# A change to a kernel

A Trainium2 kernel in raw Bass. Each change is traced through the code before it is run; then its result is given, and at the end why.

## The inputs

The reference program's inputs, by name, type and shape:

~~~text
L0_attn_x: float32 [1, 2048, 128]
L0_attn_Wq: float32 [128, 128]
L0_attn_Wk: float32 [128, 128]
L0_attn_Wv: float32 [128, 128]
L0_attn_Wo: float32 [128, 128]
L0_ffn_router_w: float32 [8, 128]
L0_ffn_gate_w: float32 [8, 352, 128]
L0_ffn_up_w: float32 [8, 352, 128]
L0_ffn_down_w: float32 [8, 128, 352]
L1_attn_w_qkv: float32 [128, 3072]
L1_attn_w_conv: float32 [16, 1, 13, 1]
L1_attn_w_fc: float32 [1024, 128]
L1_attn_b_fc: float32 [128]
L1_ffn_gate_w: float32 [8, 128]
L1_ffn_wg: float32 [8, 64, 128]
L1_ffn_wu: float32 [8, 64, 128]
L1_ffn_wd: float32 [8, 128, 64]
L1_ffn_sg: float32 [64, 128]
L1_ffn_su: float32 [64, 128]
L1_ffn_sd: float32 [128, 64]
~~~

## The kernel

This version passes the check below. Parts that the changes do not touch are left out, as marked.

~~~python
from contextlib import ExitStack
import concourse.bass as bass
from concourse import mybir
ALU = mybir.AluOpType
ACT = mybir.ActivationFunctionType
AX = mybir.AxisListType.X
F32 = mybir.dt.float32
BF16 = mybir.dt.bfloat16
I32 = mybir.dt.int32
NT = 16
NS = 32
NTS = 23
class Queues:
# ... lines 14 to 22 left out
    def op(self, engine, fn, waits=(), s=None, by=1):
        token = None
        if s is not None:
            self.sem(s)
            self.count[s] += by
            token = (s, self.count[s])
        self.lists[engine].append((fn, [w for w in waits if w is not None], s, by))
        return token
    def pe(self, fn, w=(), s=None):
        return self.op("tensor", fn, w, s)
    def dve(self, fn, w=(), s=None):
        return self.op("vector", fn, w, s)
    def act(self, fn, w=(), s=None):
        return self.op("scalar", fn, w, s)
    def pool(self, fn, w=(), s=None):
        return self.op("gpsimd", fn, w, s)
    def dma(self, out, in_, w=(), s=None, eng="sync"):
        return self.op(eng, lambda e: e.dma_start(out, in_), w, s, 16)
    def emit(self, engine, e):
        seen = {}
        for fn, waits, s, by in self.lists[engine]:
            for name, value in waits:
                if seen.get(name, 0) < value:
                    e.wait_ge(self.sems[name], value)
                    seen[name] = value
            ins = fn(e)
            if s is not None and ins is not None:
                ins.then_inc(self.sems[s], by)
def build(nc, t, out, STOP=99):
    with ExitStack() as ctx:
        q = Queues(nc, ctx)
# ... lines 54 to 61 stand in the diff
        XN = sb("XN", 2048)
        XNT = sb("XNT", 2048)
        RA = sb("RA", 16384)
        RB = sb("RB", 8192)
        RC = sb("RC", NS * 8 * 18 + 16)
        RD = sb("RD", 4096)
        RE = sb("RE", 4096)
        RP = sb("RP", 6144)
        ident = sb("ident", 128)
        identb = sb("identb", 128, dt=BF16)
        wqk = sb("wqk", 256)
        wv = sb("wv", 128)
        wo = sb("wo", 128)
        mask = sb("mask", 128)
        st = sb("st", 16 * 6)
        mv = sb("mv", 32)
        sd = sb("sd", 16)
        rs = sb("rs", 16)
        nt = sb("nt", 16)
# ... lines 81 to 89 stand in the diff
        EID = sb("EID", NTS + 1, parts=1, dt=I32)[:, 0:NTS]
        Xv = X[:, :].rearrange("p (c d) -> p c d", d=128)
        XNv = XN[:, :].rearrange("p (c d) -> p c d", d=128)
        XNTv = XNT[:, :].rearrange("p (c d) -> p c d", d=128)
        ld_x = [q.dma(Xv[:, 4 * g:4 * g + 4, :],
                      t["x"].rearrange("(c p) d -> p c d", p=128)[:, 4 * g:4 * g + 4, :], s=f"ldx{g}")
                for g in range(4)]
        ld_id = q.dma(ident[:, :], t["ident"], s="ldid")
        ld_w = q.dma(wqk[:, :], t["wqk"], s="ldw")
        ld_w = q.dma(wv[:, :], t["wv"], s="ldw")
        ld_w = q.dma(wo[:, :], t["wo"], s="ldw")
        ld_w = q.dma(mask[:, :], t["mask"], s="ldw")
# ... lines 102 to 104 left out
        ld_s0 = q.dma(RP[:, 0:1536], t["stack"], s="lds")
# ... lines 106 to 112 left out
        ld_c = q.dma(cst[:, :], t["cst"], s="ldr")
        def layernorm_stats(c, w):
            a = q.dve(lambda e: e.bn_stats(st[:, 6 * c:6 * c + 6], Xv[:, c, :]), w, s="bn")
            return q.dve(lambda e: e.bn_aggr(mv[:, 2 * c:2 * c + 2], st[:, 6 * c:6 * c + 6]), [a], s="bn")
        def layernorm_scale(a, b, w):
            v = mv[:, :].rearrange("p (c two) -> p c two", two=2)
            x1 = q.dve(lambda e: e.tensor_scalar(sd[:, a:b], v[:, a:b, 1], 1e-5, None, ALU.add), w, s="va")
            x2 = q.act(lambda e: e.activation(sd[:, a:b], sd[:, a:b], ACT.Sqrt), [x1], s="sq")
            return q.dve(lambda e: e.reciprocal(rs[:, a:b], sd[:, a:b]), [x2], s="rs")
        def newton_steps(a, b, w):
            v = mv[:, :].rearrange("p (c two) -> p c two", two=2)
            x, y, u = sd[:, a:b], rs[:, a:b], nt[:, a:b]
            k = q.dve(lambda e: e.tensor_scalar(x, v[:, a:b, 1], 1e-5, None, ALU.add), w, s="nw")
            yield k
            k = q.dve(lambda e: e.tensor_scalar(y.bitcast(I32), x.bitcast(I32), -0.5, float(0x5f3759df),
                                                ALU.mult, ALU.add), [k], s="nw")
            yield k
            for _ in range(3):
                k = q.dve(lambda e: e.scalar_tensor_tensor(u, y, -0.5, x, ALU.mult, ALU.mult), [k], s="nw")
                yield k
                k = q.dve(lambda e: e.tensor_tensor(u, u, y, ALU.mult), [k], s="nw")
# ... lines 134 to 141 stand in the diff
        KBv = RA[:, :].bitcast(BF16).rearrange("p (r s k) -> p r s k", r=8, s=NS)
        QT = RB[:, :].bitcast(BF16).rearrange("p (r n) -> p r n", r=8)
        OT = RD[:, :].rearrange("p (i n) -> p i n", i=2)
        zr = q.pool(lambda e: e.memset(zero[:, :], 0.0), s="zr")
        z_vb = q.pool(lambda e: e.memset(RC[:, :], 0.0), [zr], s="zvb")
        o0 = q.pool(lambda e: e.memset(VB[0:64, :, :, 8:9], 1.0), [z_vb], s="zvb")
        o1 = q.pool(lambda e: e.memset(VB[64:128, :, :, 17:18], 1.0), [z_vb], s="zvb")
        z_kb = []
        for half, lo in ((0, 64), (64, 0)):
            for r in range(8):
# ... lines 152 to 160 stand in the diff
        qkc = [None] * 16
        vev = [None] * 4
        ssq = [None] * 16
        sqs = [None] * 16
        nq3 = [None] * 4
        SQ = [RP[:, 0:256], RP[:, 256:512]]
        def norm0(g):
            c4 = range(4 * g, 4 * g + 4)
            stats = [layernorm_stats(c, [ld_x[g]]) for c in c4]
            sc = layernorm_scale(4 * g, 4 * g + 4, [stats[-1]])
            for c in c4:
                xn[c] = layernorm_apply(c, [sc])
        def turn0(c):
            b = PS[c % 2]
            tpa[c] = q.pe(lambda e: e.transpose(b[:, 0:128], XNv[:, c, :], ident[:, :]),
                          [xn[c], ld_id, ev[c - 2] if c >= 2 else None], s="tp")
            ev[c] = q.act(lambda e: e.activation(XNTv[:, c, :], b[:, 0:128], ACT.Copy), [tpa[c]], s="ev")
        def project0(c):
            b2 = PS[2 + c % 2]
# ... lines 180 to 189 left out
            for sl in range(2):
                for half in range(2):
                    col = 64 * (2 * (c % 4) + sl)
# ... lines 193 to 210 left out
        tk_done = [None] * 16
        sd_done, qn_done = [None] * 16, [None] * 16
# ... lines 213 to 241 left out
        def stack_turn(c):
# ... lines 243 to 258 left out
            k1 = q.act(lambda e: e.activation(KBv[64:128, :, 2 * c:2 * c + 2, 64:128], kv[64:128], ACT.Copy),
# ... lines 260 to 263 left out
        units = [(i, s) for i in range(2) for s in range(NS)]
        exp_done, m_dve, m_pool, pv_done = {}, {}, {}, {}
# ... lines 266 to 268 left out
        def scores(n):
            i, s = units[n]
            bb = [PS[2 * (n % 2)], PS[2 * (n % 2) + 1]]
            lo = lo_col(s)
# ... lines 273 to 300 left out
        def pv(n):
# ... lines 302 to 304 left out
            lo = lo_col(s)
# ... lines 306 to 349 left out
        def turn_out(c):
# ... lines 351 to 353 left out
            for i in range(2):
                tp = q.pe(lambda e, i=i: e.transpose(b[:, 128 * i:128 * i + 128],
# ... lines 356 to 359 left out
            on_done[c] = q.dve(lambda e: e.tensor_tensor(
                XNv[:, c, :].rearrange("p (r z d) -> p r z d", r=8, z=2),
                v[:, :, 0:18].rearrange("p r (z k) -> p r z k", z=2)[:, :, :, 0:8],
                RDN[k].rearrange("p (r z) -> p r z", z=2).unsqueeze(3).to_broadcast([128, 8, 2, 8]), ALU.mult),
                [rd], s="onn")
        def turn_heads(c):
            b = out_banks(c)[1]
            tpn_done[c] = q.pe(lambda e: e.transpose(b[:, 0:128], XNv[:, c, :], ident[:, :]),
                               [on_done[c], x1[c - 1] if 0 < c <= 12 else None, *kb_done[15]], s="tpn")
            otn[c] = q.act(lambda e: e.activation(OTN[c % 4], b[:, 0:128], ACT.Copy), [tpn_done[c]], s="otn")
        def output(c):
            b = out_banks(c)[1]
            mm = q.pe(lambda e: e.matmul(b[:, 128:256], OTN[c % 4], wo[:, :], start=True, stop=True),
                      [otn[c]], s="mwo")
            x1[c] = q.dve(lambda e: e.tensor_tensor(Xv[:, c, :], b[:, 128:256], Xv[:, c, :], ALU.add), [mm], s="x1")
            st1[c] = layernorm_stats(c, [x1[c]])
            if c % 4 == 3:
                later.append(norms(c // 4))
        def norms(g):
# ... lines 379 to 385 stand in the diff
            while steps and later:
                if next(later[0], "end") == "end":
                    later.pop(0)
                steps -= 1
# ... lines 390 to 396 stand in the diff
                lg_free[:] = [tv1[c]]
# ... lines 398 to 403 stand in the diff
        LAG = 3
        for n in range(len(units) + LAG):
            if n < len(units):
                i, s = units[n]
                scores(n)
                if i == 0 and s % 2 == 0 and s < 12:
# ... lines 410 to 415 stand in the diff
                    ready += [4 * g + k for k in range(4)]
            if n % 2 == 0:
                if turned:
                    output(turned.pop(0))
                if routed:
                    route(routed.pop(0))
                if ready and ready[0] < 12:
                    c = ready.pop(0)
                    turn_out(c)
                    turned.append(c)
            else:
                if turned:
                    turn_heads(turned[0])
                if normed:
                    routed.append(normed.pop(0))
# ... lines 431 to 449 left out
            route(c)
        for c in normed[:-4]:
            turn_norm(c)
            route(c)
        for c in range(12, 16):
            turn_norm(c)
# ... lines 456 to 484 stand in the diff
            val, mx, m2 = F[:, 64:192], F[:, 192:208], F[:, 208:224]
            TT, PD, EB = F[:, 224:352], F[:, 352:360], F[:, 360:376]
            EN, BA = EB[:, 0:8], EB[:, 8:16]
            pi, ei = POS[:, :], EID[:, :]
            ev8 = F[0:1, 376:376 + 8 * NTS]
            onesb = tri[:, 128:256]
            lg = PS[6][:, 384:512].rearrange("p (c e) -> p c e", e=8)
            w8 = cst[:, 0:8].unsqueeze(1).to_broadcast([128, 16, 8])
            def b16(v):
                return v.unsqueeze(2).to_broadcast([128, 16, 8])
# ... lines 495 to 517 left out
            ch(lambda e: e.tensor_reduce(PD, big, AX, ALU.add))
            ch(lambda e: e.tensor_tensor(val.rearrange("p (k e) -> p k e", e=8),
                                         PD.unsqueeze(1).to_broadcast([128, 16, 8]),
                                         cst[:, 192:320].rearrange("p (k e) -> p k e", e=8), ALU.mult))
            ch(lambda e: e.tensor_reduce(EB, val.rearrange("p (k e) -> p k e", e=8), AX, ALU.add))
            ch(lambda e: e.tensor_tensor(e3(TT), e3(PS[3][:, 0:128]), BA.unsqueeze(1).to_broadcast([128, 16, 8]),
                                         ALU.add), [pm])
            ch(lambda e: e.tensor_tensor(TT, TT, OH, ALU.mult))
            ch(lambda e: e.tensor_reduce(mx, e3(TT), AX, ALU.add))
            pos = ch(lambda e: e.tensor_copy(pi, mx))
            ev3 = ev8.rearrange("p (t e) -> p t e", e=8)
            ch(lambda e: e.tensor_tensor(ev3, EN[0:1, :].unsqueeze(1).to_broadcast([1, NTS, 8]),
                                         cst[0:1, 8:8 + NTS].unsqueeze(2).to_broadcast([1, NTS, 8]), ALU.is_le))
            ch(lambda e: e.tensor_reduce(F[0:1, 880:880 + NTS], ev3, AX, ALU.add))
            eid = ch(lambda e: e.tensor_scalar(ei, F[0:1, 880:880 + NTS], 7.0, None, ALU.min))
# ... lines 533 to 553 stand in the diff
                    loads(0)
                if n % 4 == 0 and g + 1 < (NTS + 3) // 4:
                    loads(g + 1)
                b = PS[0]
# ... lines 558 to 565 stand in the diff
                q.pe(lambda e: e.matmul(bg[:, 0:352], XT[n % 2], GU[:, bass.ds(regs[n], 1), 0:352], start=True, stop=True),
                     [xe[n], ld_gu, hh.get(n - 2), chain[0]])
                gu[n] = q.pe(lambda e: e.matmul(bu[:, 0:352], XT[n % 2], GU[:, bass.ds(regs[n], 1), 352:704],
                                                start=True, stop=True), s="gu")
                sg[n] = q.act(lambda e: e.activation(SG[n % 2], bg[:, 0:352], ACT.Silu), [gu[n], hh.get(n - 2)], s="sg")
                hh[n] = q.dve(lambda e: e.tensor_tensor(H[n % 2][:, 0:352], SG[n % 2], bu[:, 0:352], ALU.mult),
                              [sg[n], hz[1], ht.get(n - 2)], s="hh")
            def down(n):
                b, b2 = PS[6], PS[7]
                for k in range(3):
                    ht[n] = q.pe(lambda e, k=k: e.transpose(b[:, 128 * k:128 * k + 128],
                                                            H[n % 2][:, 128 * k:128 * k + 128], ident[:, :]),
                                 [hh[n], he.get(n - 1), x1[15]], s="ht")
                he[n] = q.dve(lambda e: e.tensor_copy(HT[n % 2], b[:, 0:384]), [ht[n], dd.get(n - 2)], s="he")
            def down2(n):
                b2 = PS[7]
                for k in range(3):
                    dd[n] = q.pe(lambda e, k=k: e.matmul(b2[:, 0:128], HT[n % 2][:, 128 * k:128 * k + 128],
# ... lines 584 to 595 stand in the diff
                if 1 <= n <= NTS:
                    up(n - 1)
                if 2 <= n <= NTS + 1:
                    down(n - 2)
# ... lines 600 to 632 stand in the diff
            AT = [RA[:, 9728 + 512 * k:10240 + 512 * k] for k in range(3)]
            CT = RA[:, 0:8192].rearrange("p (c n) -> p c n", c=4)
# ... lines 635 to 641 stand in the diff
            AZ, T1, T2, T3 = (F[:, 768 + 128 * k:896 + 128 * k] for k in range(4))
            AV = F[:, 1280:1536]
            sc2 = F[:, 1568:1600]
            AXT = sm[:, 0:512]
            ZT = sm[0:64, 512:1024]
            e2 = F[:, 1600:1728]
# ... lines 648 to 675 stand in the diff
                return v.unsqueeze(2).to_broadcast([128, 4, 32])
# ... lines 677 to 683 stand in the diff
            k1 = q.dve(lambda e: e.transpose(aT, a_), [k1], s="p0")
            k1 = q.dve(lambda e: e.tensor_reduce(sc2[:, 12:16], c3(a_), AX, ALU.add), [k1], s="p0")
            k1 = q.dve(lambda e: e.tensor_reduce(sc2[:, 16:20], c3(aT), AX, ALU.add), [k1], s="p0")
            k1 = q.dve(lambda e: e.tensor_reduce(sc2[:, 20:22], sc2[:, 12:20].rearrange("p (z c) -> p z c", z=2),
                                                 AX, ALU.max), [k1], s="p0")
            inits = [k1]
            def start_sums():
                q.pe(lambda e: e.transpose(PS[7][0:1, 128:256], sc2[:, 20:21], ident[:, :]), [inits[0]])
                m = q.pe(lambda e: e.transpose(PS[7][0:1, 256:384], sc2[:, 21:22], ident[:, :]), s="p0p")
                k1 = q.dve(lambda e: e.tensor_reduce(sc2[0:1, 22:24], PS[7][0:1, 128:384].rearrange(
                    "p (z c) -> p z c", z=2), AX, ALU.max), [m], s="p0")
                k1 = q.dve(lambda e: e.tensor_tensor(sc2[0:1, 24:25], sc2[0:1, 22:23], sc2[0:1, 23:24], ALU.mult),
                           [k1], s="p0")
                inits[0] = q.dve(lambda e: e.reciprocal(sc2[0:1, 25:26], sc2[0:1, 24:25]), [k1], s="p0")
            def start_z():
                m = q.pe(lambda e: e.matmul(PS[7][:, 384:385], ones_row, sc2[0:1, 25:26], start=True, stop=True),
                         [inits[0], ld_c], s="p0p")
                k1 = q.dve(lambda e: e.tensor_copy(sc2[:, 26:27], PS[7][:, 384:385]), [m], s="p0")
                k1 = q.dve(lambda e: e.tensor_scalar(ZZ[0][:, 0:128], aT, sc2[:, 26:27], None, ALU.mult), [k1], s="p0")
# ... lines 703 to 714 left out
            def pinv_stages():
                yield from (start_sums, start_z)
                for it in range(6):
# ... lines 718 to 723 left out
                    def st2():
                        m = heads_mm(0, AZ, T1, zs)
                        zs[0] = q.dve(lambda e: e.scalar_tensor_tensor(c3(T2), eye, 15.0, c3(PS[7][:, 0:128]),
                                                                       ALU.mult, ALU.subtract), [m], s="pd")
                    def st3():
                        m = heads_mm(0, AZ, T2, zs)
                        x = q.dve(lambda e: e.scalar_tensor_tensor(c3(T1), eye, 13.0, c3(PS[7][:, 0:128]),
                                                                   ALU.mult, ALU.subtract), [m], s="pd")
                        zs[0] = q.dve(lambda e: e.tensor_scalar(T3, T1, 0.25, None, ALU.mult), [x], s="pd")
# ... lines 733 to 735 left out
                        zs[0] = q.dve(lambda e: e.transpose(z2[:, 128:256], z2[:, 0:128]), [x], s="pd")
                    yield from (st1, st2, st3, st4)
            ex, evt, axe, ave, rc = {}, {}, {}, {}, {}
            s3_, tt_, ax_ = {}, {}, {}
            sums3, rec3, nm3 = sc2[:, 27:31], sm[:, 1024:1028], sm[:, 1028:1032]
            def landmark_scores(c, gs):
# ... lines 742 to 748 stand in the diff
                    ex[c] = q.act(lambda e: e.activation(E3[c % 2], PSA[:, 0:2048], ACT.Exp, bias=nm3[:, c:c + 1],
                                                         accum_out=sums3[:, c:c + 1]), [mxx, tt_.get(c - 2)], s="ex3")
            def landmark_turn(c):
                for g in range(4):
                    for k in range(4):
                        kk = 4 * g + k
                        tt_[c] = q.pe(lambda e, g=g, k=k, kk=kk: e.transpose(
                            PS[g][:, 128 * k:128 * k + 128], E3[c % 2][:, 128 * kk:128 * kk + 128], ident[:, :]),
                            [ex[c]], s="tt3")
                    v = E3T[c % 2][:, 4 * g:4 * g + 4, :]
                    if g % 2:
                        evt[c, g] = q.act(lambda e, g=g, v=v: e.activation(
                            v, PS[g].rearrange("p (k n) -> p k n", k=4), ACT.Copy), [tt_[c], ax_.get(c - 2)], s="evt1")
                    else:
                        evt[c, g] = q.dve(lambda e, g=g, v=v: e.tensor_copy(
                            v, PS[g].rearrange("p (k n) -> p k n", k=4)), [tt_[c], ax_.get(c - 2)], s="evt0")
                rc[c] = q.dve(lambda e: e.reciprocal(rec3[:, c:c + 1], sums3[:, c:c + 1]), [ex[c]], s="rc3")
            def landmark_tokens(c, kks):
                for kk in kks:
                    ax_[c] = q.pe(lambda e, kk=kk: e.matmul(PS[4][:, 128 * c:128 * c + 128], XNv[:, kk, :],
                                                            E3T[c % 2][:, kk, :], start=kk == 0, stop=kk == 15),
                                  [evt[c, kk // 4], ave.get(c - 1)], s="ax")
                if kks[-1] == 15:
                    axe[c] = q.act(lambda e: e.activation(AXT[:, 128 * c:128 * c + 128],
                                                          PS[4][:, 128 * c:128 * c + 128], ACT.Copy), [ax_[c]], s="axe")
            def landmark_values(c):
# ... lines 775 to 782 stand in the diff
            R1_ = [sm[:, 1088 + 16 * k:1104 + 16 * k] for k in range(3)]
            rec_, e1_, at_, sb1, cv_, cte = {}, {}, {}, {}, {}, {}
            NW = 18
            tok_a = [None]
            def window(w):
                a = 116 * w if w < 17 else 1920
                lo = 0 if w == 0 else 6 if w < 17 else 58
                return a, lo, 128 if w == 17 else 122
            def token_scores(w):
                a = window(w)[0]
                m = q.pe(lambda e: e.matmul(PS[5], XNT[:, a:a + 128], A, start=True, stop=True),
                         [tok_a[0], sb1.get(w - 1)], s="s1")
# ... lines 795 to 799 left out
                k1 = q.dve(lambda e: e.tensor_reduce(m1, bv, AX, ALU.max), [m, rec_.get(w - 3)], s="d1")
                sb1[w] = q.dve(lambda e: e.tensor_tensor(dv, bv, bh(m1), ALU.subtract), [k1, at_.get(w - 3)], s="d1")
                e1_[w] = q.act(lambda e: e.activation(D1[w % 3], D1[w % 3], ACT.Exp), [sb1[w]], s="e1")
            def token_weights(w):
                dv = D1[w % 3].rearrange("p (h n) -> p h n", n=32)
                m1, r1_ = M1[w % 3], R1_[w % 3]
                k1 = q.dve(lambda e: e.tensor_reduce(m1, dv, AX, ALU.add), [e1_[w]], s="d1")
                k1 = rec_[w] = q.dve(lambda e: e.reciprocal(r1_, m1), [k1, at_.get(w - 3)], s="d1")
                at_[w] = q.pool(lambda e: e.tensor_tensor(
                    AT[w % 3].rearrange("p (h n) -> p h n", n=32), dv,
                    r1_.unsqueeze(2).to_broadcast([128, 16, 32]), ALU.mult), [k1, cv_.get(w - 3)], s="at1")
            def convolve(w):
                a, lo, hi = window(w)
                n = hi - lo
                for c in range(4):
                    for j in range(4):
# ... lines 816 to 822 stand in the diff
            main = []
            for c in range(4):
                main.append(lambda c=c: landmark_scores(c, (0, 1)))
                main.append(lambda c=c: landmark_scores(c, (2, 3)))
                if c:
                    main.append(lambda c=c: landmark_tokens(c - 1, range(0, 8)))
                    main.append(lambda c=c: landmark_tokens(c - 1, range(8, 16)))
                main.append(lambda c=c: landmark_turn(c))
                if c:
                    main.append(lambda c=c: landmark_values(c - 1))
            main.append(lambda: landmark_tokens(3, range(0, 8)))
            main.append(lambda: landmark_tokens(3, range(8, 16)))
            main.append(lambda: None)
            main.append(lambda: landmark_values(3))
            stages = list(pinv_stages())
            def windows():
# ... lines 839 to 841 left out
                for w in range(NW + 2):
                    def step(w=w):
                        if w < NW:
                            token_scores(w)
                        if 1 <= w <= NW:
                            token_weights(w - 1)
                        if w >= 2:
                            convolve(w - 2)
# ... lines 850 to 885 left out
        def ffn1(final):
            F = RP
            SG = [F[:, 512 + 576 * k:1088 + 576 * k] for k in range(2)]
            H = [F[:, 1664 + 576 * k:2240 + 576 * k] for k in range(2)]
            HT = [F[:, 2816 + 640 * k:3456 + 640 * k] for k in range(2)]
            pr, oh, p2, cw = (F[:, 4096 + 128 * k:4224 + 128 * k] for k in range(4))
            m1, m2 = F[:, 4608:4624], F[:, 4624:4640]
            later, st3, xn3, tv, lm, lgr, cwd = [], {}, {}, {}, {}, {}, {}
            def step(k=2):
                while later and k:
                    if next(later[0], "end") == "end":
                        later.pop(0)
                    else:
                        later.append(later.pop(0))
                    k -= 1
# ... lines 901 to 912 left out
            def turn_norms(g):
                while 4 * g + 3 not in xn3:
                    step(1)
                for d in range(4 * g, 4 * g + 4):
                    tp = q.pe(lambda e, d=d: e.transpose(PS[6][:, 128 * (d % 4):128 * (d % 4) + 128], XNv[:, d, :],
# ... lines 918 to 964 left out
            sg, hh, hw, ht, he, dd, x4 = ({} for _ in range(7))
# ... lines 966 to 1051 left out
        def _(e):
            q.emit("sync", e)
        @block.tensor
        def _(e):
            q.emit("tensor", e)
        @block.vector
        def _(e):
            q.emit("vector", e)
        @block.scalar
        def _(e):
            q.emit("scalar", e)
        @block.gpsimd
        def _(e):
            q.emit("gpsimd", e)
def layouts(inputs):
# ... lines 1067 to 1076 left out
    col = np.arange(64)
    kl = (p % 64)[:, None]
# ... lines 1079 to 1098 left out
                st[:, k, 0, :, 6 + 3 * r + z] = (ph == r)[:, None]
                st[:, k, 1, :, 6 + 3 * r + z] = v
    t["stack"] = st.reshape(128, 1536)
    gu = np.concatenate([a["L0_ffn_gate_w"], a["L0_ffn_up_w"]], 1)
    t["gu"] = gu.transpose(2, 0, 1).reshape(128, 8 * 704)
    dw = np.zeros((8, 384, 128), f32)
# ... lines 1105 to 1111 stand in the diff
    cst[:, 32:160] = 1
    cst[:, 160:192] = np.arange(32)[None] == (p % 32)[:, None]
    cst[:, 0:8] = 8 - np.arange(8)
# ... lines 1115 to 1121 stand in the diff
    t["bfc"] = np.broadcast_to(a["L1_attn_b_fc"][None], (128, 128))
    tz = np.zeros((128, 16, 140), f32)
    for k in range(13):
        tz[p, :, p + 12 - k] = a["L1_attn_w_conv"][:, 0, k, 0][None]
    t["tz"] = tz
    t["w3"] = np.concatenate([a["L1_ffn_wg"].reshape(512, 128).T, a["L1_ffn_wu"].reshape(512, 128).T,
                              a["L1_ffn_sg"].T, a["L1_ffn_su"].T, a["L1_ffn_gate_w"].T], 1)
    d3 = np.zeros((640, 128), f32)
# ... lines 1130 to 1132 left out
    t["tri"] = np.concatenate([np.triu(np.ones((128, 128)), 1), np.ones((128, 128))], 1).astype(f32)
    return {k: np.ascontiguousarray(v) for k, v in t.items()}
# ... lines 1135 to 1145 left out
~~~

## The check

Each version is built for the chip and then run in the instruction-level simulator with its race detector on. The run must end, and the outputs must be finite and agree with the reference within bounds. A version can fail by a data race, a semaphore race, a deadlock, NaN or inf, wrong values, a read of memory that it has not written, or a refusal by the build. The simulator fills memory that was never written with NaN and refuses most reads of bytes that still belong to an earlier tile. The race detector takes semaphore waits and drains, with what follows from them, as order. Queue order serves between TensorE's matmuls and transposes, except in the row-tile case below; on another engine it does not order a compute instruction's write after an earlier compute instruction's read, whatever the distance. It also counts as data races, when nothing orders them, two engines on one PSUM bank and 32-partition quadrant, reads included; two matmuls from different row tiles of one tiling mode into one bank and quadrant; and two Pool instructions in which different Q7 cores both read or both write the same 16 partitions, the cores being counted from each operand's start partition. A wait on an engine's compute instruction covers its earlier compute instructions. Most reads of SBUF or PSUM bytes last written under another tensor's name are refused, padding included.

## Change 1, to the kernel above

~~~diff
--- before.py
+++ after.py
@@ -54,8 +54,8 @@
         def sb(name, words, parts=128, dt=F32):
             return ctx.enter_context(nc.sbuf_tensor(name, [parts, words], dt))
         t = dict(t)
-        for name in ("xs", "ys"):
-            t[name] = nc.dram_tensor(name, (NTS * 128, 128), F32, kind="Internal").ap()
+        xs = nc.dram_tensor("xs", (NTS * 128, 129), F32, kind="Internal").ap()
+        ys = nc.dram_tensor("ys", (2048 + 128, 128), F32, kind="Internal").ap()
         PSA = ctx.enter_context(nc.psum_tensor("ps", [128, 4096], F32))
         PS = [PSA[:, 512 * i:512 * i + 512] for i in range(8)]
         X = sb("X", 2048)
@@ -81,9 +81,9 @@
         ss = RD[:, 2048:2560]
         rn = RD[:, 2560:3072]
         sm = sb("sm", 1320)
-        zero = sb("zero", 128)
+        zero = sb("zero", 129)
         rt = sb("rt", 8)
-        cst = sb("cst", 320)
+        cst = sb("cst", 340)
         tri = sb("tri", 256, dt=BF16)
         bfc = sb("bfc", 128)
         POS = sb("POS", 16, dt=I32)
@@ -134,8 +134,8 @@
                 yield k
                 k = q.dve(lambda e: e.scalar_tensor_tensor(y, u, 1.5, y, ALU.add, ALU.mult), [k], s="nw")
                 yield k
-        def layernorm_apply(c, w):
-            return q.dve(lambda e: e.tensor_scalar(XNv[:, c, :], Xv[:, c, :], mv[:, 2 * c:2 * c + 1],
+        def layernorm_apply(c, w, out=None):
+            return q.dve(lambda e: e.tensor_scalar(XNv[:, c, :] if out is None else out, Xv[:, c, :], mv[:, 2 * c:2 * c + 1],
                                                    rs[:, c:c + 1], ALU.subtract, ALU.mult), w, s="xn")
         QK = RE[:, :].rearrange("p (c f) -> p c f", c=16)
         VB = RC[:, 0:NS * 8 * 18].rearrange("p (s r f) -> p s r f", s=NS, r=8)
@@ -152,9 +152,9 @@
                 z = KBv[half:half + 64, r, :, lo:lo + 64].bitcast(F32)
                 z_kb.append(q.pool(lambda e, z=z: e.memset(z, 0.0), [o1, z_kb[-1] if r == 0 and half else None],
                                    s="zkb"))
-        xs, ys = t["xs"], t["ys"]
         xs_v = xs.rearrange("(t p) d -> p t d", p=128)
-        xs_zero = q.dma(xs_v, zero[:, :].unsqueeze(1).to_broadcast([128, NTS, 128]), [zr], s="xsz")
+        zc = q.dve(lambda e: e.tensor_copy(zero[:, 128:129], cst[:, 336:337]), [zr, ld_c], s="zc")
+        xs_zero = q.dma(xs_v, zero[:, :].unsqueeze(1).to_broadcast([128, NTS, 129]), [zc], s="xsz")
         xn = [None] * 16
         ev = [None] * 16
         tpa = [None] * 16
@@ -379,7 +379,7 @@
             for k in newton_steps(4 * g, 4 * g + 4, [st1[4 * g + 3]]):
                 yield
             for d in range(4 * g, 4 * g + 4):
-                xn1[d] = layernorm_apply(d, [k, tpn_done[d]])
+                xn1[d] = layernorm_apply(d, [k, xe_id], XE[:, d, 0:128])
                 normed.append(d)
                 yield
         def step_norms(steps):
@@ -390,7 +390,7 @@
         def turn_norm(c):
             b, col = (PS[6], 256) if c < 12 else (PS[c % 4], 0)
             w = [on_done[max(on_done)]] if c < 12 else [*(x1[k] for k in range(12, 16))]
-            tp = q.pe(lambda e: e.transpose(b[:, col:col + 128], XNv[:, c, :], ident[:, :]),
+            tp = q.pe(lambda e: e.transpose(b[:, col:col + 128], XE[:, c, 0:128], ident[:, :]),
                       [xn1[c]] + w, s="tp")
             tv1[c] = q.act(lambda e: e.activation(XNTv[:, c, :], b[:, col:col + 128], ACT.Copy), [tp], s="ev")
             if c < 12:
@@ -398,6 +398,8 @@
         def route(c):
             rmm[c] = q.pe(lambda e: e.matmul(PS[6][:, 384 + 8 * c:392 + 8 * c], XNTv[:, c, :], rt[:, :],
                                              start=True, stop=True), [tv1[c], ld_c], s="rmm")
+        XE = RE[:, 0:16 * 129].rearrange("p (c d) -> p c d", d=129)
+        xe_id = None
         on_done, tpn_done, otn, st1, xn1, tv1, rmm = ({} for _ in range(7))
         lg_free, later = [], []
         ready, turned, normed, routed = [], [], [], []
@@ -410,6 +412,8 @@
                     if 11 + s // 2 < 16:
                         stack_parts(11 + s // 2)
                     stack_turn(10 + s // 2)
+                if n == NS:
+                    xe_id = q.dve(lambda e: e.tensor_copy(XE[:, :, 128], cst[:, 320:336]), [sd_done[15], ld_c], s="zc")
             if n >= LAG:
                 g = pv(n - LAG)
                 if g is not None and units[n - LAG][0] == 1:
@@ -456,29 +460,28 @@
         for c in range(12, 16):
             route(c)
         last = x1[15]
-        ys_v = ys.rearrange("(t p) d -> p t d", p=128)
+        ys_v = ys[0:2048, :].rearrange("(c p) d -> p c d", p=128)
         GU = RA[:, 0:5632].rearrange("p (e n) -> p e n", e=8)
-        DW = RE[:, 0:3072].rearrange("p (e k n) -> p e k n", e=8, k=3)
-        ld_dw = q.dma(RE[:, 0:3072], t["dw"], [tk_done[15]], s="lddw")
+        DW = RB[:, 0:3072].rearrange("p (e k n) -> p e k n", e=8, k=3)
+        ld_dw = q.dma(RB[:, 0:3072], t["dw"], [pv_done[NS - 1]], s="lddw")
         ld_gu = q.dma(RA[:, 0:5632], t["gu"], [pv_done[NS - 1]], s="ldgu")
-        W1 = RB[:, 0:3072]
+        WV = RB[:, 7168:8192]
+        MM = [RA[:, 11264 + 2048 * k:13312 + 2048 * k].rearrange("p (j c d) -> p j c d", j=4, c=4) for k in range(2)]
         WqT = RB[0:64, 3072:5120].rearrange("p (h d) -> p h d", h=16)
         WkT = RB[0:64, 5120:7168].rearrange("p (h d) -> p h d", h=16)
         TZ = RC[:, 0:2240].rearrange("p (h n) -> p h n", h=16)
         WF = RC[0:64, 2240:4288].rearrange("p (h d) -> p h d", h=16)
-        lw = q.dma(W1, t["w1"], [pv_done[len(units) - 1]], s="ldw1")
+        lw = q.dma(WV, t["w1"], [pv_done[len(units) - 1]], s="ldw1")
         lw = q.dma(WqT, t["wqT"], [pv_done[len(units) - 1]], s="ldw1")
         lw = q.dma(WkT, t["wkT"], [pv_done[len(units) - 1]], s="ldw1")
         lt = q.dma(TZ, t["tz"], [pv_done[len(units) - 1]], s="ldt")
         lt = q.dma(WF, t["wf"], [pv_done[len(units) - 1]], s="ldt")
         lt = q.dma(bfc[:, :], t["bfc"], s="ldt")
-        tz = q.pool(lambda e: e.tensor_tensor(TZ[:, :, 6:134], TZ[:, :, 6:134],
-                                              ident[:, :].unsqueeze(1).to_broadcast([128, 16, 128]), ALU.add),
-                    [lt], s="tz")
         W3 = RD[:, 0:1160]
         D3 = RD[:, 1160:1800].rearrange("p (k n) -> p k n", k=5)
         lw3 = q.dma(W3, t["w3"], [tpn_done[15], ot_done[7]], s="ldw3")
         lw3 = q.dma(RD[:, 1160:1800], t["d3"], [tpn_done[15], ot_done[7]], s="ldw3")
+        tz_, me = [None], [None] * 4
         def ffn0(last):
             F = RP
             OH = F[:, 0:64].bitcast(BF16)
@@ -533,21 +536,36 @@
             for c in range(16):
                 scat = q.op("gpsimd", lambda e, c=c: e.indirect_dma_start(
                     out=xs, out_offset=bass.IndirectOffsetOnAxis(ap=pi[:, c:c + 1], axis=0),
-                    in_=XNv[:, c, :], in_offset=None), [pos, xs_zero], "scat", 16)
-            XS = [F[:, 1024 + 512 * k:1536 + 512 * k] for k in range(2)]
-            XT = [F[:, 2048 + 128 * k:2176 + 128 * k] for k in range(2)]
-            SG = [F[:, 2304 + 384 * k:2304 + 384 * k + 352] for k in range(2)]
-            H = [F[:, 3072 + 384 * k:3456 + 384 * k] for k in range(2)]
-            HT = [F[:, 3840 + 384 * k:4224 + 384 * k] for k in range(2)]
-            Y = [F[:, 4608 + 512 * k:5120 + 512 * k] for k in range(2)]
+                    in_=XE[:, c, :], in_offset=None), [pos, xs_zero], "scat", 16)
+            tz_[0] = q.pool(lambda e: e.tensor_tensor(TZ[:, :, 6:134], TZ[:, :, 6:134],
+                                                  ident[:, :].unsqueeze(1).to_broadcast([128, 16, 128]), ALU.add),
+                        [lt], s="tz")
+            for k in range(2):
+                for j in range(4):
+                    b = PS[(0, 1, 2, 5)[j]]
+                    for c in range(4):
+                        h = 4 * c + j
+                        lhs, rhs = (WqT, WkT) if k == 0 else (WkT, WqT)
+                        mp_ = q.pe(lambda e, b=b, c=c, h=h, lhs=lhs, rhs=rhs: e.matmul(
+                            b[:, 128 * c:128 * c + 128], lhs[:, h, :], rhs[:, h, :], start=True, stop=True),
+                            [lw, me[j], tv1[15]], s="mp2")
+                    me[j] = q.act(lambda e, b=b, j=j, k=k: e.activation(
+                        MM[k][:, j, :, :], b.rearrange("p (c d) -> p c d", c=4), ACT.Copy), [mp_], s="me")
+            XS = [F[:, 1024 + 516 * k:1540 + 516 * k].rearrange("p (t d) -> p t d", d=129) for k in range(2)]
+            XT = [F[:, 2056 + 128 * k:2184 + 128 * k] for k in range(2)]
+            SG = [F[:, 2312 + 384 * k:2312 + 384 * k + 352] for k in range(2)]
+            H = [F[:, 3080 + 384 * k:3464 + 384 * k] for k in range(2)]
+            HT = [F[:, 3848 + 384 * k:4232 + 384 * k] for k in range(2)]
+            Y = [F[:, 4616 + 128 * k:4744 + 128 * k] for k in range(4)]
+            ID = F[:, 5128:5128 + NTS].bitcast(I32)
             hz = [q.dve(lambda e, k=k: e.memset(H[k][:, 352:384], 0.0), [tk_done[15]], s="hz") for k in range(2)]
-            ld, tr, xe, gu, sg, hh, ht, he, dd, ye, yst = ({} for _ in range(11))
+            ld, tr, xe, gu, sg, hh, ht, he, dd, ye, yst, idc = ({} for _ in range(12))
             regs = {}
             def loads(g):
                 n = min(4, NTS - 4 * g)
                 k = g % 2
-                v = XS[k].rearrange("p (t d) -> p t d", d=128)
-                ld[g] = q.dma(v[:, 0:n, :], xs_v[:, 4 * g:4 * g + n, :], [scat, tr.get(4 * g - 5)], s=f"ldxs{k}")
+                ld[g] = q.dma(XS[k][:, 0:n, :], xs_v[:, 4 * g:4 * g + n, :], [scat, tr.get(4 * g - 5), idc.get(g - 2)],
+                              s=f"ldxs{k}")
             def turn(n):
                 g = n // 4
                 if n == 0:
@@ -558,8 +576,11 @@
                 def expert(e):
                     regs[n] = e.value_load(ei[0:1, n:n + 1], min_val=0, max_val=7)
                 q.pe(expert, [eid])
-                tr[n] = q.pe(lambda e: e.transpose(b[:, 0:128], XS[g % 2][:, 128 * (n % 4):128 * (n % 4) + 128],
-                                                   ident[:, :]), [ld[g], xe.get(n - 1), tv1[14]], s="trx")
+                if n % 4 == 0:
+                    m = min(4, NTS - n)
+                    idc[g] = q.dve(lambda e: e.tensor_copy(ID[:, n:n + m], XS[g % 2][:, 0:m, 128]), [ld[g]], s="idc")
+                tr[n] = q.pe(lambda e: e.transpose(b[:, 0:128], XS[g % 2][:, n % 4, 0:128],
+                                                   ident[:, :]), [ld[g], xe.get(n - 1), me[3]], s="trx")
                 xe[n] = q.act(lambda e: e.activation(XT[n % 2], b[:, 0:128], ACT.Copy), [tr[n], gu.get(n - 2)], s="xe")
             def up(n):
                 bg, bu = PS[2 + n % 2], PS[4 + n % 2]
@@ -584,12 +605,10 @@
                                                          DW[:, bass.ds(regs[n], 1), k, :], start=k == 0, stop=k == 2),
                                  [he[n], ye.get(n - 1), ld_dw], s="dd")
                 g = n // 4
-                ye[n] = q.act(lambda e: e.activation(Y[g % 2][:, 128 * (n % 4):128 * (n % 4) + 128], b2[:, 0:128], ACT.Copy),
-                              [dd[n], yst.get(g - 2)], s="ye")
-                if n % 4 == 3 or n == NTS - 1:
-                    m = n % 4 + 1
-                    yst[g] = q.dma(ys_v[:, 4 * g:4 * g + m, :],
-                                   Y[g % 2].rearrange("p (t d) -> p t d", d=128)[:, 0:m, :], [ye[n]], s=f"yst{g % 2}")
+                ye[n] = q.act(lambda e: e.activation(Y[n % 4], b2[:, 0:128], ACT.Copy), [dd[n], yst.get(n - 4)], s="ye")
+                yst[n] = q.op("gpsimd", lambda e: e.indirect_dma_start(
+                    out=ys, out_offset=bass.IndirectOffsetOnAxis(ap=ID[:, n:n + 1], axis=0),
+                    in_=Y[n % 4], in_offset=None), [ye[n], idc[g]], f"yst{n % 4}", 16)
             for n in range(NTS + 3):
                 if n < NTS:
                     turn(n)
@@ -600,33 +619,49 @@
                 if n >= 3:
                     down2(n - 3)
             warm = q.act(lambda e: e.activation(nt[:, 0:1], zero[:, 0:1], ACT.Exp), [ye[NTS - 1]], s="warm")
-            for c in range(16):
-                gat = q.op("gpsimd", lambda e, c=c: e.indirect_dma_start(
-                    out=XNv[:, c, :], out_offset=None, in_=ys,
-                    in_offset=bass.IndirectOffsetOnAxis(ap=pi[:, c:c + 1], axis=0)), [yst[5], yst[4], scat], f"gat{c}", 16)
-                x2[c] = q.dve(lambda e, c=c: e.tensor_tensor(Xv[:, c, :], Xv[:, c, :], XNv[:, c, :], ALU.add),
-                              [gat], s="x2")
-                st2 = layernorm_stats(c, [x2[c]])
-                if c % 4 == 3:
-                    for k in newton_steps(c - 3, c + 1, [st2, warm]):
-                        pass
-                    for d in range(c - 3, c + 1):
-                        xn2[d] = layernorm_apply(d, [k])
-                        xbias[d] = q.dve(lambda e, d=d: e.tensor_tensor(Xv[:, d, :], Xv[:, d, :], bfc[:, :], ALU.add),
-                                         [xn2[d], lt], s="xbias")
-                    g = c // 4
-                    for d in range(c - 3, c + 1):
-                        tp = q.pe(lambda e, d=d, g=g: e.transpose(PS[g % 2][:, 128 * (d % 4):128 * (d % 4) + 128],
-                                                                  XNv[:, d, :], ident[:, :]),
-                                  [xn2[d], tv2.get(g - 2)], s="tp")
-                    tv2[g] = q.act(lambda e, g=g: e.activation(XNT[:, 512 * g:512 * g + 512], PS[g % 2], ACT.Copy),
-                                   [tp], s="ev")
-                    xb[g] = q.dve(lambda e, g=g: e.tensor_reduce(
-                        XB[:, 8 * g:8 * g + 8], XNT[:, 512 * g:512 * g + 512].rearrange("p (m l) -> p m l", l=64),
-                        AX, ALU.add), [tv2[g]], s="xb")
+            for g in range(4):
+                gat[g] = q.dma(XNv[:, 4 * g:4 * g + 4, :], ys_v[:, 4 * g:4 * g + 4, :],
+                               [*(yst[n] for n in range(NTS - 4, NTS)), *(tpn_done[c] for c in range(16)) ], s=f"gat{g}")
+            later = []
+            def norms2(g):
+                for k in newton_steps(4 * g, 4 * g + 4, [st2[g], warm]):
+                    yield
+                f = slice(4 * g, 4 * g + 4)
+                k = q.dve(lambda e: e.scalar_tensor_tensor(
+                    nt[:, f], mv[:, :].rearrange("p (c two) -> p c two", two=2)[:, f, 0], -1.0, rs[:, f],
+                    ALU.mult, ALU.mult), [k], s="nw")
+                for d in range(4 * g, 4 * g + 4):
+                    xn2[d] = q.act(lambda e, d=d: e.activation(XNv[:, d, :], Xv[:, d, :], ACT.Identity,
+                                                               bias=nt[:, d:d + 1], scale=rs[:, d:d + 1]), [k], s="xn2")
+                    xbias[d] = q.pool(lambda e, d=d: e.tensor_tensor(Xv[:, d, :], Xv[:, d, :], bfc[:, :], ALU.add),
+                                      [xn2[d], lt], s="xbias")
+                    tp = q.pe(lambda e, d=d: e.transpose(PS[g % 2][:, 128 * (d % 4):128 * (d % 4) + 128],
+                                                         XNv[:, d, :], ident[:, :]),
+                              [xn2[d], tv2.get(g - 2)], s="tp")
+                tv2[g] = q.act(lambda e: e.activation(XNT[:, 512 * g:512 * g + 512], PS[g % 2], ACT.Copy),
+                               [tp], s="ev")
+                yield
+                xb[g] = q.dve(lambda e: e.tensor_reduce(
+                    XB[:, 8 * g:8 * g + 8], XNT[:, 512 * g:512 * g + 512].rearrange("p (m l) -> p m l", l=64),
+                    AX, ALU.add), [tv2[g]], s="xb")
+            def step(k):
+                while later and k:
+                    if next(later[0], "end") == "end":
+                        later.pop(0)
+                    k -= 1
+            for g in range(4):
+                f = slice(512 * g, 512 * g + 512)
+                a = q.dve(lambda e, f=f: e.tensor_tensor(X[:, f], X[:, f], XN[:, f], ALU.add), [gat[g]], s="x2")
+                for c in range(4 * g, 4 * g + 4):
+                    step(2)
+                    x2[c] = a
+                    st2[g] = layernorm_stats(c, [a])
+                    step(2)
+                later.append(norms2(g))
+            step(99)
             return x2[15]
         x2 = [None] * 16
-        xn2, xbias, tv2, xb = ({} for _ in range(4))
+        xn2, xbias, tv2, xb, gat, st2 = ({} for _ in range(6))
         XB = RP[:, 4096 + 1536:4096 + 1568]
         def attn1(last):
             D1 = [RA[:, 8192 + 512 * k:8704 + 512 * k] for k in range(3)]
@@ -635,7 +670,7 @@
             E3 = [RP[:, 2048 * k:2048 * k + 2048] for k in range(2)]
             E3T = [RE[:, 2048 * k:2048 * k + 2048].rearrange("p (c n) -> p c n", c=16) for k in range(2)]
             A, B = RD[:, 1800:2312], RD[:, 2312:2824]
-            QL, KL = RD[0:64, 2824:3336], RD[0:64, 3336:3848]
+            BT = [RD[:, 2824 + 512 * k:3336 + 512 * k] for k in range(2)]
             F = RP[:, 4096:6144]
             a_, aT = F[:, 0:128], F[:, 128:256]
             ZZ = [F[:, 256:512], F[:, 512:768]]
@@ -648,28 +683,23 @@
             G = RP[:, 0:512]
             ones_row = cst[0:1, 32:160]
             eye = cst[:, 160:192].unsqueeze(1).to_broadcast([128, 4, 32])
-            for h in range(16):
-                ql = q.pe(lambda e, h=h: e.matmul(PS[2][0:64, 32 * h:32 * h + 32], W1[:, 64 * h:64 * h + 64], XB,
-                                                  start=True, stop=True), [xb[3], lw], s="ql")
-            for h in range(16):
-                kl = q.pe(lambda e, h=h: e.matmul(PS[3][0:64, 32 * h:32 * h + 32], W1[:, 1024 + 64 * h:1088 + 64 * h],
-                                                  XB, start=True, stop=True), s="kl")
-            qe = q.act(lambda e: e.activation(QL, PS[2][0:64, :], ACT.Copy, scale=1.0 / 512), [ql], s="qe")
-            ke = q.act(lambda e: e.activation(KL, PS[3][0:64, :], ACT.Copy, scale=1.0 / 64), [kl], s="ke")
+            def side(k, bank, bank2, dst, w):
+                for j in range(4):
+                    m = q.pe(lambda e, j=j: e.matmul(PS[bank][32 * j:32 * j + 32, :], XB, MM[k][:, j, :, :],
+                                                     start=True, stop=True), w, s="sd")
+                m = q.act(lambda e: e.activation(BT[k], PS[bank], ACT.Copy, scale=1.0 / 512), [m], s="sde")
+                for c in range(4):
+                    n = q.pe(lambda e, c=c: e.transpose(PS[bank2][:, 128 * c:128 * c + 128],
+                                                        BT[k][:, 128 * c:128 * c + 128], ident[:, :]), [m], s="sdt")
+                return q.act(lambda e: e.activation(dst, PS[bank2], ACT.Copy), [n], s="be")
+            be = side(0, 2, 3, B, [xb[3], me[3]])
             for h in range(16):
                 j, c = h % 4, h // 4
                 s2 = q.pe(lambda e, h=h, j=j, c=c: e.matmul(
-                    PS[7][32 * j:32 * j + 32, 32 * c:32 * c + 32], QL[:, 32 * h:32 * h + 32],
-                    KL[:, 32 * h:32 * h + 32], start=True, stop=True), [qe, ke], s="s2")
-            for h in range(16):
-                ba = q.pe(lambda e, h=h: e.matmul(PS[4][:, 32 * h:32 * h + 32], WkT[:, h, :],
-                                                  QL[:, 32 * h:32 * h + 32], start=True, stop=True), [], s="ba")
-            be = q.act(lambda e: e.activation(B, PS[4], ACT.Copy), [ba], s="be")
+                    PS[7][32 * j:32 * j + 32, 32 * c:32 * c + 32], B[:, 32 * h:32 * h + 32], XB,
+                    start=True, stop=True), [be], s="s2")
             def tokens_side():
-                for h in range(16):
-                    aa = q.pe(lambda e, h=h: e.matmul(PS[5][:, 32 * h:32 * h + 32], WqT[:, h, :],
-                                                      KL[:, 32 * h:32 * h + 32], start=True, stop=True), [], s="aa")
-                return q.act(lambda e: e.activation(A, PS[5], ACT.Copy, scale=0.125), [aa], s="ae")
+                return side(1, 4, 5, A, [])
             def c3(v):
                 return v.rearrange("p (c n) -> p c n", n=32)
             def bc(v):
@@ -677,7 +707,7 @@
             mx, nm, sums = sc2[:, 0:4], sc2[:, 4:8], sc2[:, 8:12]
             k1 = q.dve(lambda e: e.tensor_reduce(mx, c3(PS[7][:, 0:128]), AX, ALU.max), [s2], s="p0")
             k1 = q.dve(lambda e: e.tensor_tensor(c3(e2), c3(PS[7][:, 0:128]), bc(mx), ALU.subtract), [k1], s="p0")
-            k2 = q.act(lambda e: e.activation(e2, e2, ACT.Exp), [k1], s="p0a")
+            k2 = q.act(lambda e: e.activation(e2, e2, ACT.Exp, scale=1.0 / 64), [k1], s="p0a")
             k1 = q.dve(lambda e: e.tensor_reduce(sums, c3(e2), AX, ALU.add), [k2], s="p0")
             k1 = q.dve(lambda e: e.reciprocal(nm, sums), [k1], s="p0")
             k1 = q.dve(lambda e: e.tensor_tensor(c3(a_), c3(e2), bc(nm), ALU.mult), [k1], s="p0")
@@ -742,7 +772,7 @@
                 for g in gs:
                     s3_[c] = q.pe(lambda e, g=g: e.matmul(PS[g], B[:, 128 * c:128 * c + 128],
                                                           XNT[:, 512 * g:512 * g + 512], start=True, stop=True),
-                                  [be, qe, ke, evt.get((c - 1, g))], s="s3")
+                                  [be, evt.get((c - 1, g))], s="s3")
                 if gs[-1] == 3:
                     mxx = q.dve(lambda e: e.tensor_reduce(nm3[:, c:c + 1], PSA[:, 0:2048], AX, ALU.max, negate=True),
                                 [s3_[c]], s="mx3")
@@ -775,8 +805,8 @@
                 for j in range(4):
                     h = 4 * c + j
                     av = q.pe(lambda e, j=j, h=h: e.matmul(PS[4][32 * j:32 * j + 32, 0:64], AXT[:, 32 * h:32 * h + 32],
-                                                           W1[:, 2048 + 64 * h:2112 + 64 * h], start=True, stop=True),
-                              [axe[c]], s="av")
+                                                           WV[:, 64 * h:64 * h + 64], start=True, stop=True),
+                              [axe[c], lw], s="av")
                 ave[c] = q.dve(lambda e: e.tensor_scalar(AV[:, 64 * c:64 * c + 64], PS[4][:, 0:64],
                                                          rec3[:, c:c + 1], None, ALU.mult), [av, rc[c]], s="ave")
             M1 = [sm[:, 1040 + 16 * k:1056 + 16 * k] for k in range(3)]
@@ -816,7 +846,7 @@
                         h = 4 * c + j
                         cv_[w] = q.pe(lambda e, h=h, j=j, c=c: e.matmul(
                             PS[6][32 * j:32 * j + 32, 128 * c:128 * c + n], AT[w % 3][:, 32 * h:32 * h + 32],
-                            TZ[:, h, lo + 6:hi + 6], start=True, stop=True), [at_[w], tz, cte.get(w - 1)], s="cv")
+                            TZ[:, h, lo + 6:hi + 6], start=True, stop=True), [at_[w], tz_[0], cte.get(w - 1)], s="cv")
                 cte[w] = q.act(lambda e: e.activation(
                     CT[:, :, a + lo:a + hi], PS[6].rearrange("p (c n) -> p c n", c=4)[:, :, 0:n], ACT.Copy),
                     [cv_[w]], s="cte")
@@ -1105,7 +1135,9 @@
     dw[:, :352] = a["L0_ffn_down_w"].transpose(0, 2, 1)
     t["dw"] = dw.reshape(8, 3, 128, 128).transpose(2, 0, 1, 3).reshape(128, 3072)
     t["rt"] = a["L0_ffn_router_w"].T
-    cst = np.zeros((128, 320), f32)
+    cst = np.zeros((128, 340), f32)
+    cst[:, 320:336] = np.arange(128)[:, None] + 128 * np.arange(16)[None]
+    cst[:, 336] = 2048 + np.arange(128)
     e = np.arange(8)
     cst[:, 192:256] = 128.0 * (e[None] <= e[:, None]).reshape(64)
     cst[:, 256:320] = 128.0 * (e[None] < e[:, None]).reshape(64)
@@ -1115,7 +1147,7 @@
     cst[:, 8:31] = 128 * np.arange(23)
     t["cst"] = cst
     w = a["L1_attn_w_qkv"]
-    t["w1"] = w
+    t["w1"] = w[:, 2048:3072]
     t["wqT"] = w[:, 0:1024].T.reshape(16, 64, 128).transpose(1, 0, 2)
     t["wkT"] = w[:, 1024:2048].T.reshape(16, 64, 128).transpose(1, 0, 2)
     t["wf"] = a["L1_attn_w_fc"].reshape(16, 64, 128).transpose(1, 0, 2)
~~~

### Trace

1. Hunks in order.
- `xs` becomes 129 wide; `ys` becomes 2176 rows. `zero` 129, `cst` 340.
- `layernorm_apply` takes `out`. `zc` copies `cst[:, 336]` into `zero[:, 128]`.
- `xn1` writes `XE`, a view of `RE[:, 0:2064]`; `xe_id` writes token ids into column 128.
- `DW` moves to `RB[:, 0:3072]`, `WV` to `RB[:, 7168:8192]`, new `MM` in `RA[:, 11264:15360]`.
- ffn0: scatter from `XE`, `MM` matmuls on banks 0, 1, 2, 5, new `F` offsets, `ID`, `idc`, indirect scatter `yst` with semaphores `yst0..3`.
- Plain `gat` loads, `norms2` spread over DVE, ACT and Pool.
- attn1: `side()`, new `s2`, Exp scale, `WV`, `tz_`.
- layouts: id columns, `w1` cut to 1024 columns.

2. `zc`. It waits `zr` and `ld_c`; `xs_zero` waits `zc`. `warm` reads `zero[:, 0:1]`, written by `zr`. Semaphore `zc` gets 1, then 2 from `xe_id`, both on DVE in order. Padding rows carry id 2048+p, inside the 2176 rows of `ys`.

3. `XE` over `QK`. `xe_id` is queued at n=32 and waits `sd_done[15]`; the last `stack_turn(15)` is at n=10. `norms` first runs after `output(3)`, past n=35, so `xe_id` is a token by then and `xn1` waits on it. Whether `sd_done[15]` covers all readers of `QK` lies in lines left out. The dropped `tpn_done[d]` guarded `XNv`, which `xn1` no longer writes.

4. `DW` over `QT`. `ld_dw` waits `pv_done[NS - 1]`. Unit 31 is the last with i=0, and `scores` runs to n=63. The neighbouring loads into `RB[:, 3072:8192]` wait `pv_done[len(units) - 1]`, which suggests `QT` lives to unit 63. The question is whether the dict key is n or s. `ld_gu` uses the same token over `RA[:, 0:5632]`. `KBv` has r=8, so each r spans 2048 words, and 5632 words cover r=0, 1 and part of 2. With two passes i, r=4i..4i+3 belongs to pass i, and these rows are dead after unit 31. `QT` has 1024 words per r, so `RB[:, 0:3072]` is r=0..2, the same pass. This fits the printed shapes; the index lines in `scores` are left out.

5. `MM` over `KBv`. Words 11264..15360 are r=5..7, read by PE in pass 1. The writer `me` (ACT) waits `mp_`, a later PE instruction, and a wait covers earlier PE instructions. `D1` ends at 9728 and `AT` at 9728+1536=11264, so nothing overlaps.

6. `MM` banks. `mp_` waits `lw`, `me[j]`, `tv1[15]`. `tv1[12..15]` are the ACT reads of banks 0..3. The `x1` reads on DVE precede through `turn_norm`'s wait on `x1[12..15]`. `PS[3]` and `PS[6]`, which the routing chain uses, are avoided. Second trip k=1 waits `me[j]` of k=0. The token is the last of four matmuls per bank. `tr[0]` waits `me[3]` (value 8), which covers all eight ACT copies, and the `up` matmuls to banks 2..5 follow on PE. Sixteen matmuls use 64 rows from partition 0, one row tile. `lw` waits 48, the full count of three DMAs.

7. `F` layout. `XS` 1024..2056, `XT` to 2312, `SG` to 3048, `H` 3080..3848, `HT` to 4616, `Y` to 5128, `ID` to 5151. `XB` sits at 5632. All disjoint.

8. `loads`. turn(0) queues `loads(0)`, `loads(1)`, then `idc[0]`. turn(4) queues `loads(2)`, waiting `tr[3]` and `idc[0]`. Both readers of `XS[0]` are covered. Each `ldxs` semaphore has one DMA in flight at a time. For g=5, n=20, m=3, `ID[:, 20:23]`.

9. `idc` lambda. It captures `n`, `m`, `g`, locals of the `turn` call, so no late binding. It converts float ids to int32, as `pos` does with `tensor_copy(pi, mx)`; ids are below 2176 and exact.

10. `yst` SBUF side and semaphores. `ye[n]` waits `yst[n-4]` on the same semaphore; `yst[n]` waits `ye[n]`, so each semaphore has one DMA in flight. The earlier `yst` on that semaphore completes before the next is issued. `gat` waits `yst[19..22]`, the last on each of the four semaphores, so all 23 scatters are complete.

11. `yst` DRAM side. Do two scatters write the same rows of `ys` without order? There are 23·128 = 2944 slots for 2048 tokens, so 896 slots are padding with id 2048+p. Within one tile p is unique, so indices in one DMA are unique. Across tiles, padding at partition p always targets row 2048+p.
- Each expert's last tile is partly padded at its top partitions. Eight experts fill at most 16+7 tiles, typically about 20, so the trailing tiles are wholly padding.
- Tiles 21 and 22, or any trailing tile and a partly padded one within three places, both write row 2175.
- `yst[22]` waits `ye[22]` and `idc[5]`. `ye[22]` waits `dd[22]` and `yst[18]`. Through the ACT queue only `yst[≤18]` is known complete. `yst[19]`, `yst[20]`, `yst[21]` are not waited on.
- The Trainium skill, "DMA: Bandwidth & Descriptors", states that two DMAs through the same queue are not ordered and only the completion semaphore orders them.
So `yst[21]` and `yst[22]` write the same DRAM rows with nothing between them.

12. Comparison with `scat`. The sixteen scatters into `xs` also run unordered, but `pi` gives every token its own slot, so their bytes are disjoint. The `ys` scatters overlap in actual bytes, the dummy rows. The overlap exists whichever way the destination is counted: by whole tensor or by indexed row. With experts of about two tiles each, partial tiles lie within three places of each other, so the overlap also arises early in the loop.

13. `gat` into `XNv`. It waits all `tpn_done`, the last readers of `XNv`; the `on_done` writes precede them. Rows 0..2047 of `ys` are each written once.

14. `norms2`. `st` and `mv` columns are per chunk. `nt[:, f]` is written after the last Newton step `k`, and `warm`'s write to `nt[:, 0:1]` is waited on. `xn2` overwrites `XNv[d]`, read by `a`; `k` follows `st2`, which follows `a`. `xbias` waits `xn2[d]`, which follows the `bn_stats` reads. The Pool operands all start at partition 0 and are in SBUF. `step(99)` drains: 15 yields per group, at most 60 remain. `tv2[g-2]` exists because `later[0]` runs to its end first.

15. attn1. `side(0)` writes four column tiles of bank 2, N=512, then transposes to bank 3. Layout: `B` column 128c+32j matches h=4c+j. `BT` is 2824..3848, within `RD`. Scale: old logits were XB·M·XB/(512·64); new ones 1/512 then Exp scale 1/64, equal. `A` had 0.125/64 = 1/512, equal. `side(1)` uses banks 4 and 5 with no waits; its call site is left out. If queued before the landmark work, earlier readers of bank 4 are covered by `xb[3]`. `E3T` over `XE` comes long after `scat`.

16. Weighing. Steps 3, 4 and 15 rest partly on lines left out and show no fault. The values look right, since dummy rows are never read. The fault shown by the printed lines is step 11: `yst` scatters on different semaphores write rows 2048..2175 of `ys` with no wait between neighbours. It holds on every schedule once padding lies in nearby tiles, which the 896 spare slots make near certain. The forecast is a write-write data race in DRAM.

Verdict before the run: it fails with a data race (chance of passing: 36 in 100).

### Result

The version failed with a data race.

~~~text
RaceCondition: Single-core race (core 0)
WRITE(ys) without proper synchronization with prior op WRITE(ys) that updates s_yst1 to 16, but this WRITE only waited on s_yst1 >= 0. Both are SDMA packets (numbered per (queue, engine) ring, over the whole run, in the order their producers registered them): prior is packet #17 on SWDGE queue 0 (qPoolDynamic) engine 14; current is packet #19 on SWDGE queue 0 (qPoolDynamic) engine 14: same ring (engine 14), but no packet from #17 up to (not including) #19 carries DMB or WB, and a bit on the later packet itself orders nothing before it. Remedy: DMB or WB on the earlier packet (or one between th [cut]
Prior Instruction I-7478 :  PL DMACopy out=[dt.float32@ys_set:[[128, 2176], [1, 128]]] in=[dt.float32@RP_set+4744:[[6144, 128], [1, 128]], dt.int32@RP_set+5129:[[6144, 128], [1, 1]], R[Pool_last_index_7476]] queue=qPoolDynamic mode=Copy oob_is_err=True cce_op=AluOpType.bypass single_packet=False ant_dge_precooked=False  update:S[s_yst1]+=16
Current Instruction I-7486 :  PL DMACopy out=[dt.float32@ys_set:[[128, 2176], [1, 128]]] in=[dt.float32@RP_set+5000:[[6144, 128], [1, 128]], dt.int32@RP_set+5131:[[6144, 128], [1, 1]], R[Pool_last_index_7484]] queue=qPoolDynamic mode=Copy oob_is_err=True cce_op=AluOpType.bypass single_packet=False ant_dge_precooked=False  update:S[s_yst3]+=16
~~~

## Trying a fix

Step 11 found this fault. Both writes go to `ys`: the prior increments `s_yst1`, the current, updating `s_yst3`, waited on `s_yst1 >= 0`; they share engine 14's ring as packets #17 and #19. Each scatter needs its predecessor's completion. The message is cut in its remedy.

~~~diff
--- before.py
+++ after.py
@@ -609,5 +609,5 @@
                 yst[n] = q.op("gpsimd", lambda e: e.indirect_dma_start(
                     out=ys, out_offset=bass.IndirectOffsetOnAxis(ap=ID[:, n:n + 1], axis=0),
-                    in_=Y[n % 4], in_offset=None), [ye[n], idc[g]], f"yst{n % 4}", 16)
+                    in_=Y[n % 4], in_offset=None), [ye[n], idc[g], yst.get(n - 1)], f"yst{n % 4}", 16)
             for n in range(NTS + 3):
                 if n < NTS:
~~~

Each scatter now waits for all 16 increments of the one before it, so all 23 form one chain and no two writes to a dummy row are in flight together. The wait names an earlier queued DMA, so it adds no cycle, and each semaphore still has one DMA in flight. The remaining risk is a fault hidden in attn1, above all `side(1)` on bank 4, whose call site is left out. A pass is likely. Chance of passing: 77 in 100.

The patched version passed the check.

The run confirms the order: the patched version passed (it was not run on a chip). The wait cures the race but over-orders. "Each scatter needs its predecessor's completion" is too wide: the first has none, and tiles that share no padding row need no wait. The overlap among the `yst` scatters is given up. A separate set of 128 padding rows per tile is another place to mend: it needs ids that differ by tile, where `cst[:, 336]` now gives every tile the same ones, and a larger `ys`.

## Why change 1 failed

The rule comes from the Trainium skill, "DMA: Bandwidth & Descriptors": even on one engine and queue, a DMA's write is not ordered after an earlier DMA's write, and the completion semaphore is the order that a kernel author has. Before the change no such order was needed: each plain `yst` store wrote its own tiles of `ys_v`.

On a chip (not run) the order is open, but `ys_v = ys[0:2048, :]` never reads those rows, so only the checker objects.

The trace in hindsight. Step 11 decided it. It worked tiles 21 and 22; the run stopped at tiles 1 and 3, the early case of step 12.

False: step 6, "Sixteen matmuls": 2·4·4 = 32. Step 14, "15 yields per group, at most 60 remain": `newton_steps` yields 2+3·3 = 11, `norms2` one more, so 12 per group and at most 48.

Settled: the patched version keeps the sixteen `scat` scatters into `xs` unordered among themselves and passes, so the detector counts indexed rows, not the whole tensor. Steps 3, 4 and 15 rested on left-out lines; the patched version leaves those accesses unchanged, so the check accepts them.

To carry over. When a change adds indirect scatters that are in flight together, work out the destination row of every slot, padding slots included: within each DMA the indices must be unique, and where two of the DMAs share a row, a wait that shows the earlier one complete, or an explicit drain on GpSimd, must stand between them.
